# A change to a kernel

A Trainium2 kernel in Tile. Each change is traced through the code before it is run; then its result is given, and at the end why.

## The kernel

This version passes the check below.

~~~python
from contextlib import ExitStack
import concourse.bass as bass
import concourse.tile as tile
from concourse import mybir
from concourse._compat import with_exitstack
from concourse.masks import make_identity
F32 = mybir.dt.float32
AF = mybir.ActivationFunctionType
ALU = mybir.AluOpType
AX = mybir.AxisListType
PSUM = bass.MemoryType.PSUM
P = 128
NEG = -1.0e30
EPS = 1e-5
@with_exitstack
def decoder_kernel(
    ctx: ExitStack,
    tc: tile.TileContext,
    x: bass.AP,
    ctxT: bass.AP,
    latent_w: bass.AP,
    latent_b: bass.AP,
    wd_w: bass.AP,
    wd_b: bass.AP,
    out_w: bass.AP,
    out_b: bass.AP,
    wq: bass.AP,
    wk: bass.AP,
    wv: bass.AP,
    wo: bass.AP,
    gate_w: bass.AP,
    wg: bass.AP,
    wu: bass.AP,
    wd: bass.AP,
    ws_g: bass.AP,
    ws_u: bass.AP,
    ws_d: bass.AP,
    out: bass.AP,
):
    nc = tc.nc
    B, T, C = x.shape
    S2 = ctxT.shape[2]
    L = latent_w.shape[1]
    H = wd_w.shape[1] // L
    DH = wq.shape[1] // H
    E, _, F = wg.shape
    CAP = int(T * 2.0 / E)
    TC = T // P
    DC = C // P
    FC = F // P
    HG = 4
    NG = H // HG
    ZC = H * L // P
    QC = H * DH // P
    HB = min(16, B)
    BG = P // E
    BQ = P // CAP
    NBK = HB // BQ
    SBK = BG // BQ
    XW = C + E
    LM = 64
    LR = L - LM
    QSCALE = 1.0 / float(C // H) ** 0.5
    XSCALE = float(DH) ** -0.5
    assert TC == 2 and DC == 2 and B % HB == 0 and HB % BG == 0
    assert LR * NG == 32 and HG == 4 and DH == 64 and ZC == H * LM // P + 1 and QC == 2 * HG
    assert CAP == 32 and BG * E == P and BG % BQ == 0 and HB * CAP <= 512 and NBK == 4
    const = ctx.enter_context(tc.tile_pool(name="const", bufs=1))
    dram = ctx.enter_context(tc.tile_pool(name="dram", bufs=1, space=bass.MemoryType.DRAM))
    keep = ctx.enter_context(tc.tile_pool(name="keep", bufs=1))
    ps = ctx.enter_context(tc.tile_pool(name="ps", bufs=2, space=PSUM))
    ident = const.tile([P, P], F32, name="ident")
    make_identity(nc, ident)
    mask = const.tile([P, 2 * P], F32, name="mask")
    nc.gpsimd.memset(mask, 0.0)
    nc.gpsimd.affine_select(
        out=mask[:, P:],
        in_=mask[:, P:],
        compare_op=ALU.is_ge,
        fill=NEG,
        base=0,
        pattern=[[-1, P]],
        channel_multiplier=1,
    )
    rows_i = const.tile([P, 1], mybir.dt.int32, name="rows_i")
    nc.gpsimd.iota(rows_i, pattern=[[0, 1]], base=0, channel_multiplier=1)
    nc.vector.tensor_scalar(
        rows_i, rows_i, E.bit_length() - 1, BQ - 1, ALU.logical_shift_right, ALU.bitwise_and
    )
    row0 = const.tile([P, 1], F32, name="row0")
    nc.vector.tensor_copy(row0, rows_i)
    nc.vector.tensor_scalar(row0, row0, float(T), None, ALU.mult)
    mhalf = const.tile([P, TC], F32, name="mhalf")
    nc.gpsimd.memset(mhalf, -0.5)
    VW = LM + NG * (32 + LR)
    def bank(tag, shape, name):
        n = 1
        for s in shape[1:]:
            n *= s
        t = ps.tile([P, 512], F32, tag=tag, name=name)[: shape[0], :n]
        if len(shape) == 3:
            t = t.rearrange("p (a b) -> p a b", a=shape[1])
        return t
    def urgent():
        return tc.high_priority(offset=600)
    def layernorm(pool, dst, r, name):
        mv = pool.tile([P, TC, 2], F32, tag="mv", bufs=2, name=f"mv_{name}")
        rstd = pool.tile([P, TC], F32, tag="rstd", bufs=2, name=f"rstd_{name}")
        with urgent():
            for t in range(TC):
                st = pool.tile([P, 6], F32, tag="st", bufs=2, name=f"st_{name}_{t}")
                nc.vector.bn_stats(st, r[:, t, :])
                nc.vector.bn_aggr(mv[:, t, :], st)
            nc.vector.tensor_scalar(rstd, mv[:, :, 1], EPS, None, ALU.add)
            nc.gpsimd.tensor_tensor(rstd, rstd, mhalf, ALU.pow)
            for t in range(TC):
                nc.vector.tensor_scalar(
                    dst[:, t, :],
                    r[:, t, :],
                    mv[:, t, 0:1],
                    rstd[:, t : t + 1],
                    ALU.subtract,
                    ALU.mult,
                )
    def transposed(dst, src, name):
        turned = bank("t", [P, DC, T], name)
        for d in range(DC):
            for t in range(TC):
                nc.tensor.transpose(
                    turned[:, d, t * P : (t + 1) * P], src[:, t, d * P : (d + 1) * P], ident
                )
        with urgent():
            nc.vector.tensor_copy(dst, turned)
    def project(acc, pairs):
        n = len(pairs)
        for i, (lhsT, rhs) in enumerate(pairs):
            nc.tensor.matmul(acc, lhsT, rhs, start=(i == 0), stop=(i == n - 1))
    scs = [keep.tile([P, TC, BG, E], F32, name=f"sc_{g}") for g in range(B // BG)]
    offs = [keep.tile([P, SBK, E], mybir.dt.int32, name=f"offs_{g}") for g in range(B // BG)]
    xrows = [dram.tile([BQ * T, XW], F32, tag=f"rows{k}", name=f"rows_{k}") for k in range(B // BQ)]
    acc = [dram.tile([BQ * T, C], F32, tag=f"acc{k}", name=f"acc_{k}") for k in range(B // BQ)]
    x2ts = [dram.tile([P, DC, 2, T], F32, tag=f"x2t{k}", name=f"x2t_{k}") for k in range(B // 2)]
    def block_rows(s):
        return slice((s % BQ) * T, (s % BQ + 1) * T)
    cross_pools = ExitStack()
    cw = cross_pools.enter_context(tc.tile_pool(name="cw", bufs=1))
    ap = cross_pools.enter_context(tc.tile_pool(name="ca", bufs=2))
    self_pools = ExitStack()
    wp = self_pools.enter_context(tc.tile_pool(name="sw", bufs=1))
    sp = self_pools.enter_context(tc.tile_pool(name="sa", bufs=2))
    lat_sb = wp.tile([P, DC, L], F32, name="lat_sb")
    latb = wp.tile([L, 1], F32, name="latb")
    outb = wp.tile([P, C], F32, name="outb")
    wd_sb = wp.tile([P, DC, H * L], F32, name="wd_sb")
    wdb_sb = wp.tile([L, H], F32, name="wdb_sb")
    wdbs = wp.tile([P, ZC], F32, name="wdbs")
    ow_sb = wp.tile([P, ZC, C], F32, name="ow_sb")
    wq_sb = cw.tile([P, DC, H * DH], F32, name="wq_sb")
    wk_sb = cw.tile([P, DC, H * DH], F32, name="wk_sb")
    wv_sb = cw.tile([P, DC, H * DH], F32, name="wv_sb")
    wo_sb = cw.tile([P, QC, C], F32, name="wo_sb")
    gw_sb = cw.tile([P, DC, E], F32, name="gw_sb")
    v_bufs = [wp.tile([P, TC, VW], F32, name=f"v_{k}") for k in range(2)]
    for vb in v_bufs:
        nc.gpsimd.memset(vb, 0.0)
    def first_weights():
        nc.sync.dma_start(out=lat_sb, in_=latent_w.rearrange("(c p) l -> p c l", p=P))
        nc.sync.dma_start(out=latb, in_=latent_b.unsqueeze(1))
        by_head = wd_w.rearrange("(c p) (h l) -> p c h l", p=P, l=L)
        for d in range(DC):
            nc.scalar.dma_start(
                out=wd_sb[:, d, H * LM :].rearrange("p (h l) -> p h l", l=LR),
                in_=by_head[:, d, :, LM:],
            )
        for d in range(DC):
            nc.sync.dma_start(
                out=wd_sb[:, d, : H * LM].rearrange("p (h l) -> p h l", l=LM),
                in_=by_head[:, d, :, 0:LM],
            )
        nc.sync.dma_start(out=wdb_sb, in_=wd_b)
        for h in range(H):
            nc.scalar.dma_start(
                out=wdbs[h * LR : (h + 1) * LR, ZC - 1 : ZC], in_=wd_b[LM:, h : h + 1]
            )
        for odd in range(2):
            nc.vector.tensor_scalar(
                wdbs[odd * LM : (odd + 1) * LM, 0 : H // 2],
                wdb_sb[0:LM, :].rearrange("l (c two) -> l c two", two=2)[:, :, odd],
                QSCALE,
                None,
                ALU.mult,
            )
        nc.vector.tensor_scalar(
            wdbs[:, ZC - 1 : ZC], wdbs[:, ZC - 1 : ZC], QSCALE, None, ALU.mult
        )
        nc.sync.dma_start(out=outb, in_=out_b.partition_broadcast(P))
    def load_weights(pairs):
        for t, w in pairs:
            nc.sync.dma_start(out=t, in_=w.rearrange("(c p) n -> p c n", p=P))
    def out_weights():
        by_pair = out_w.rearrange("(c two l) d -> two l c d", two=2, l=L)
        for odd in range(2):
            nc.sync.dma_start(
                out=ow_sb[odd * LM : (odd + 1) * LM, 0 : ZC - 1, :], in_=by_pair[odd, 0:LM]
            )
        for h in range(H):
            lo = (h % HG) * 32 + (h // HG) * LR
            nc.sync.dma_start(
                out=ow_sb[lo : lo + LR, ZC - 1, :], in_=out_w[h * L + LM : (h + 1) * L, :]
            )
    states = [{} for _ in range(B)]
    def load(s):
        st = states[s]
        st["nm"] = f"{s}"
        st["x"] = sp.tile([P, TC, C], F32, tag="x", name=f"x_{s}")
        nc.sync.dma_start(out=st["x"], in_=x[s].rearrange("(t p) d -> p t d", p=P))
        st["c"] = ap.tile([P, DC, S2], F32, tag="c", bufs=3, name=f"c_{s}")
        nc.sync.dma_start(out=st["c"], in_=ctxT[s].rearrange("(c p) s -> p c s", p=P))
    def turn_x(s):
        st = states[s]
        st["xT"] = sp.tile([P, DC, T], F32, tag="xT", name=f"xT_{st['nm']}")
        transposed(st["xT"], st["x"], f"pxT_{st['nm']}")
        for t in range(TC):
            nc.gpsimd.tensor_tensor(st["x"][:, t, :], st["x"][:, t, :], outb, ALU.add)
    def keys(s):
        st = states[s]
        pk = bank("mm", [L, T], f"pk_{st['nm']}")
        project(pk, [(lat_sb[:, c, :], st["xT"][:, c, :]) for c in range(DC)])
        st["kT"] = sp.tile([L, T], F32, tag="kT", name=f"kT_{st['nm']}")
        with urgent():
            nc.scalar.activation(st["kT"], pk, AF.Identity, bias=latb)
    def values(s):
        st = states[s]
        pv = bank("t", [P, TC, L], f"pv_{st['nm']}")
        for t in range(TC):
            nc.tensor.transpose(
                pv[:, t, :], st["kT"][:, t * P : (t + 1) * P], ident[:L, :L]
            )
        v = v_bufs[s % 2]
        with urgent():
            nc.vector.tensor_copy(v[:, :, 0:LM], pv[:, :, 0:LM])
            nc.vector.tensor_copy(
                v[:, :, LM:].rearrange("p t (g k) -> p t g k", g=NG)[:, :, :, 0:LR],
                pv[:, :, LM:L].unsqueeze(2).to_broadcast([P, TC, NG, LR]),
            )
        st["v"] = v
    def query_rest(s):
        st = states[s]
        pq = bank("mm", [P, T], f"pq8_{st['nm']}")
        w0 = (ZC - 1) * P
        project(pq, [(wd_sb[:, d, w0 : w0 + P], st["xT"][:, d, :]) for d in range(DC)])
        st["q8"] = sp.tile([P, T], F32, tag="q8", name=f"q8_{st['nm']}")
        with urgent():
            nc.scalar.activation(
                st["q8"], pq, AF.Identity, bias=wdbs[:, ZC - 1 : ZC], scale=QSCALE
            )
    def queries(s, g):
        st = states[s]
        qT = sp.tile([L, HG, T], F32, tag="qT", bufs=2, name=f"qT_{st['nm']}_{g}")
        st["qT", g] = qT
        for j in range(HG):
            h = g * HG + j
            nc.sync.dma_start(
                out=qT[LM:L, j, :], in_=st["q8"][h * LR : (h + 1) * LR, :]
            )
        c0 = 2 * g
        pq = bank("mm", [P, 2, T], f"pq_{st['nm']}_{g}")
        for a in range(2):
            w0 = (c0 + a) * P
            project(
                pq[:, a, :],
                [(wd_sb[:, d, w0 : w0 + P], st["xT"][:, d, :]) for d in range(DC)],
            )
        by_pair = qT[0:LM].rearrange("l (a two) t -> l a two t", two=2)
        with urgent():
            for a in range(2):
                nc.scalar.activation(
                    by_pair[:, a, 0, :],
                    pq[0:LM, a, :],
                    AF.Identity,
                    bias=wdbs[0:LM, c0 + a : c0 + a + 1],
                    scale=QSCALE,
                )
            nc.vector.scalar_tensor_tensor(
                by_pair[:, :, 1, :],
                pq[LM:P],
                QSCALE,
                wdbs[LM:P, c0 : c0 + 2].unsqueeze(2).to_broadcast([LM, 2, T]),
                ALU.mult,
                ALU.add,
            )
    BANKS = ((0, (0, 1, 2, 3)), (1, (0, 1)), (1, (2, 3)))
    def scores(s, g, k):
        st = states[s]
        t, js = BANKS[k]
        n, width = len(js), (t + 1) * P
        nm = f"{st['nm']}_{g}_{k}"
        pS = bank("s", [P, n, width], f"pS_{nm}")
        for a, j in enumerate(js):
            nc.tensor.matmul(
                pS[:, a, :],
                st["qT", g][:, j, t * P : (t + 1) * P],
                st["kT"][:, 0:width],
                start=True,
                stop=True,
            )
        sm = sp.tile([P, n, width], F32, tag="sm", bufs=5, name=f"sm_{nm}")
        m = mask[:, 2 * P - width :]
        nc.vector.tensor_tensor(
            sm, pS, m.unsqueeze(1).to_broadcast([P, n, width]), ALU.add
        )
        nmax = ap.tile([P, n], F32, tag="nmax", bufs=8, name=f"nmax_{nm}")
        nc.vector.tensor_reduce(nmax, sm, AX.X, ALU.max, negate=True)
        softmax(st, ("sm", g, k), sm, sm, nmax, n, width, nm)
    def softmax(st, key, dst, src, nmax, n, width, nm):
        rs = ap.tile([P, n, 1], F32, tag="rs", bufs=8, name=f"rs_{nm}")
        for a in range(n):
            nc.scalar.activation(
                dst[:, a, :],
                src[:, a, :],
                AF.Exp,
                bias=nmax[:, a : a + 1],
                accum_out=rs[:, a, :],
            )
        nc.vector.reciprocal(rs, rs)
        nc.gpsimd.tensor_tensor(dst, dst, rs.to_broadcast([P, n, width]), ALU.mult)
        st[key] = dst
    def turn(s, g, k):
        st = states[s]
        nm = f"{st['nm']}_{g}_{k}"
        if k == 0:
            st["pt0", g] = sp.tile([P, HG, TC, P], F32, tag="pt0", bufs=NG, name=f"pt0_{nm}")
        if k == 2:
            st["pt1", g] = sp.tile([P, HG, P], F32, tag="pt1", bufs=NG, name=f"pt1_{nm}")
        pT = bank("t", [P, HG, P], f"pT_{nm}")
        for j in range(HG):
            if k == 0:
                block = st["sm", g, 0][:, j, :]
            else:
                block = st["sm", g, 1 + j // 2][:, j % 2, (k - 1) * P : k * P]
            nc.tensor.transpose(pT[:, j, :], block, ident)
        dst = st["pt1", g] if k == 2 else st["pt0", g][:, :, k, :]
        with urgent():
            if k == 1:
                nc.vector.tensor_copy(dst, pT)
            else:
                nc.scalar.copy(dst, pT)
    def moving(st, g, j, k):
        return st["pt1", g][:, j, :] if k else st["pt0", g][:, j].rearrange("p t q -> p (t q)")
    def weigh(s, g):
        st = states[s]
        if g == 0:
            st["zT"] = sp.tile([P, ZC, T], F32, tag="zT", bufs=1, name=f"zT_{st['nm']}")
        pz = bank("y", [P, HG // 2, T], f"pz_{st['nm']}_{g}")
        for a in range(HG // 2):
            for k in range(TC):
                for odd in range(2):
                    nc.tensor.matmul(
                        pz[odd * LM : (odd + 1) * LM, a, k * P :],
                        st["v"][:, k, 0:LM],
                        moving(st, g, 2 * a + odd, k),
                        start=(k == 0),
                        stop=(k == TC - 1),
                    )
        dst = st["zT"][:, 2 * g : 2 * g + 2, :]
        with urgent():
            if g % 2:
                nc.vector.tensor_copy(dst, pz)
            else:
                nc.scalar.copy(dst, pz)
    def weigh_rest(s):
        st = states[s]
        pzr = bank("y", [P, T], f"pzr_{st['nm']}")
        for g in range(NG):
            for k in range(TC):
                for j in range(HG):
                    nc.tensor.matmul(
                        pzr[j * 32 : (j + 1) * 32, k * P :],
                        st["v"][:, k, LM + 32 * g : LM + 32 * (g + 1)],
                        moving(st, g, j, k),
                        start=(g == 0 and k == 0),
                        stop=(g == NG - 1 and k == TC - 1),
                    )
        with urgent():
            nc.scalar.copy(st["zT"][:, ZC - 1, :], pzr)
    def latent_out(s):
        st = states[s]
        po = bank("mm", [P, TC, C], f"po_{st['nm']}")
        for t in range(TC):
            project(
                po[:, t, :],
                [(st["zT"][:, c, t * P : (t + 1) * P], ow_sb[:, c, :]) for c in range(ZC)],
            )
        r1 = ap.tile([P, TC, C], F32, tag="r", name=f"r1_{st['nm']}")
        with urgent():
            nc.vector.tensor_tensor(r1, po, st["x"], ALU.add)
        st["x1"] = ap.tile([P, TC, C], F32, tag="x1", name=f"x1_{st['nm']}")
        layernorm(ap, st["x1"], r1, f"1_{st['nm']}")
    def turn_x1(s):
        st = states[s]
        st["x1T"] = ap.tile([P, DC, T], F32, tag="xnT", bufs=1, name=f"x1T_{st['nm']}")
        transposed(st["x1T"], st["x1"], f"px1T_{st['nm']}")
    def cross_keys(s, n):
        st = states[s]
        if n == 0:
            st["kxT"] = ap.tile([P, QC, S2], F32, tag="kxT", name=f"kxT_{st['nm']}")
        pkx = bank("mm", [P, 4, S2], f"pkx_{st['nm']}_{n}")
        for c in range(4):
            w0 = (4 * n + c) * P
            project(
                pkx[:, c, :],
                [(wk_sb[:, d, w0 : w0 + P], st["c"][:, d, :]) for d in range(DC)],
            )
        with urgent():
            nc.scalar.copy(st["kxT"][:, 4 * n : 4 * n + 4, :], pkx)
    def cross_values(s, n):
        st = states[s]
        if n == 0:
            st["vx"] = ap.tile([S2, H, DH], F32, tag="vx", bufs=1, name=f"vx_{st['nm']}")
        pvx = bank("mm", [S2, 512], f"pvx_{st['nm']}_{n}")
        project(
            pvx,
            [(st["c"][:, d, :], wv_sb[:, d, n * 512 : (n + 1) * 512]) for d in range(DC)],
        )
        with urgent():
            nc.scalar.copy(
                st["vx"][:, n * (H // 2) : (n + 1) * (H // 2), :],
                pvx.rearrange("p (h k) -> p h k", k=DH),
            )
    def cross_queries(s, c0, c):
        st = states[s]
        if c == 0:
            st["qxT", c0] = ap.tile([P, HG, T], F32, tag="qxT", name=f"qxT_{st['nm']}_{c0}")
        pqx = bank("mm", [P, 2, T], f"pqx_{st['nm']}_{c0 + c}")
        for a in range(2):
            w0 = (c0 + c + a) * P
            project(
                pqx[:, a, :],
                [(wq_sb[:, d, w0 : w0 + P], st["x1T"][:, d, :]) for d in range(DC)],
            )
        dst = st["qxT", c0][:, c : c + 2, :]
        with urgent():
            if c:
                nc.vector.tensor_scalar(dst, pqx, XSCALE, None, ALU.mult)
            else:
                nc.scalar.mul(dst, pqx, XSCALE)
    def cross_scores(s, c0, t):
        st = states[s]
        nm = f"{st['nm']}_{c0}_{t}"
        pLs = [bank("s", [P, HG, S2], f"pL_{nm}_{odd}") for odd in range(2)]
        for j in range(HG):
            for odd in range(2):
                rows = slice(odd * DH, (odd + 1) * DH)
                nc.tensor.matmul(
                    pLs[odd][:, j, :],
                    st["qxT", c0][rows, j, t * P : (t + 1) * P],
                    st["kxT"][rows, c0 + j, :],
                    start=True,
                    stop=True,
                )
        for odd, pL in enumerate(pLs):
            om = f"x{nm}_{odd}"
            nmax = ap.tile([P, HG], F32, tag="nmax", bufs=8, name=f"nmax_{om}")
            nc.vector.tensor_reduce(nmax, pL, AX.X, ALU.max, negate=True)
            sm = ap.tile([P, HG, S2], F32, tag="xsm", bufs=4, name=f"xsm_{om}")
            softmax(st, ("xsm", c0, t, odd), sm, pL, nmax, HG, S2, om)
    def cross_turn(s, c0, t, odd):
        st = states[s]
        nm = f"{st['nm']}_{c0}_{t}_{odd}"
        if t == 0:
            st["xpt", c0, odd] = ap.tile(
                [S2, HG, T], F32, tag=f"xpt{odd}", bufs=1, name=f"xpt_{nm}"
            )
        pT = bank("t", [S2, HG, P], f"pxT_{nm}")
        for j in range(HG):
            nc.tensor.transpose(pT[:, j, :], st["xsm", c0, t, odd][:, j, :], ident)
        dst = st["xpt", c0, odd][:, :, t * P : (t + 1) * P]
        with urgent():
            if odd:
                nc.scalar.copy(dst, pT)
            else:
                nc.vector.tensor_copy(dst, pT)
    def cross_weigh(s, c0):
        st = states[s]
        if c0 == 0:
            st["cxT"] = ap.tile([P, QC, T], F32, tag="cxT", bufs=1, name=f"cxT_{st['nm']}")
        for j0 in range(0, HG, 2):
            pc = bank("y", [P, 2, T], f"pc_{st['nm']}_{c0}_{j0}")
            for a in range(2):
                for odd in range(2):
                    nc.tensor.matmul(
                        pc[odd * DH : (odd + 1) * DH, a, :],
                        st["vx"][:, 2 * (c0 + j0 + a) + odd, :],
                        st["xpt", c0, odd][:, j0 + a, :],
                        start=True,
                        stop=True,
                    )
            dst = st["cxT"][:, c0 + j0 : c0 + j0 + 2, :]
            with urgent():
                if j0:
                    nc.scalar.copy(dst, pc)
                else:
                    nc.vector.tensor_copy(dst, pc)
    def cross_out(s):
        st = states[s]
        po2 = bank("mm", [P, TC, C], f"po2_{st['nm']}")
        for t in range(TC):
            project(
                po2[:, t, :],
                [(st["cxT"][:, c, t * P : (t + 1) * P], wo_sb[:, c, :]) for c in range(QC)],
            )
        r2 = ap.tile([P, TC, C], F32, tag="r", name=f"r2_{st['nm']}")
        with urgent():
            nc.vector.tensor_tensor(r2, po2, st["x1"], ALU.add)
        st["x2"] = ap.tile([P, TC, XW], F32, tag="x2", name=f"x2_{st['nm']}")
        layernorm(ap, st["x2"][:, :, 0:C], r2, f"2_{st['nm']}")
    def turn_x2(s):
        st = states[s]
        st["x2T"] = ap.tile([P, DC, T], F32, tag="xnT", bufs=1, name=f"x2T_{st['nm']}")
        transposed(st["x2T"], st["x2"][:, :, 0:C], f"px2T_{st['nm']}")
        nc.sync.dma_start(out=x2ts[s // 2][:, :, s % 2, :], in_=st["x2T"])
    def route(s):
        st = states[s]
        nm = st["nm"]
        pg = bank("y", [P, TC, E], f"pg_{nm}")
        for t in range(TC):
            project(
                pg[:, t, :],
                [(st["x2T"][:, d, t * P : (t + 1) * P], gw_sb[:, d, :]) for d in range(DC)],
            )
        gmax = ap.tile([P, TC], F32, tag="gmax", name=f"gmax_{nm}")
        nc.vector.tensor_reduce(gmax, pg, AX.X, ALU.max, negate=True)
        ge = ap.tile([P, TC, E], F32, tag="gexp", name=f"gexp_{nm}")
        gsum = ap.tile([P, TC, 1], F32, tag="gsum", name=f"gsum_{nm}")
        for t in range(TC):
            nc.scalar.activation(
                ge[:, t, :],
                pg[:, t, :],
                AF.Exp,
                bias=gmax[:, t : t + 1],
                accum_out=gsum[:, t, :],
            )
        nc.vector.reciprocal(gsum, gsum)
        score = scs[s // BG][:, :, s % BG, :]
        nc.vector.tensor_tensor(score, ge, gsum.to_broadcast([P, TC, E]), ALU.mult)
        nc.gpsimd.tensor_copy(st["x2"][:, :, C:], score)
        nc.sync.dma_start(
            out=xrows[s // BQ][block_rows(s), :].rearrange("(t p) d -> p t d", p=P), in_=st["x2"]
        )
        nc.sync.dma_start(
            out=acc[s // BQ][block_rows(s), :].rearrange("(t p) d -> p t d", p=P),
            in_=st["x2"][:, :, 0:C],
        )
        states[s] = {}
    def select(g):
        sc = scs[g]
        pst = bank("t", [P, T], f"pst_{g}")
        for t in range(TC):
            nc.tensor.transpose(
                pst[:, t * P : (t + 1) * P], sc[:, t].rearrange("p b e -> p (b e)"), ident
            )
        left = ap.tile([P, T], F32, tag="left", bufs=1, name=f"left_{g}")
        with urgent():
            nc.vector.tensor_copy(left, pst)
        idx = ap.tile([P, CAP], mybir.dt.uint32, tag="idx", bufs=1, name=f"idx_{g}")
        for k in range(CAP // 8):
            best = ap.tile([P, 8], F32, tag="best", name=f"best_{g}_{k}")
            nc.vector.max(best, left)
            nc.vector.max_index(idx[:, k * 8 : (k + 1) * 8], best, left)
            if k < CAP // 8 - 1:
                nc.vector.match_replace(
                    out=left, in_to_replace=best, in_values=left, imm_value=-1.0
                )
        at = ap.tile([P, CAP], F32, tag="at", bufs=2, name=f"at_{g}")
        nc.vector.tensor_copy(at, idx)
        nc.vector.tensor_scalar(at, at, row0, None, ALU.add)
        ats[g] = at
    def place(g):
        pat = bank("t", [CAP, BG, E], f"pat_{g}")
        nc.tensor.transpose(pat.rearrange("c b e -> c (b e)"), ats.pop(g), ident)
        for q in range(BQ):
            for k in range(SBK):
                nc.vector.tensor_copy(
                    offs[g][q * CAP : (q + 1) * CAP, k, :], pat[:, k * BQ + q, :]
                )
    ats = {}
    def run(step, s, *args):
        if 0 <= s < B:
            step(s, *args)
    def first_section(n):
        run(scores, n, 0, 0)
        run(scores, n, 0, 1)
        run(turn, n - 1, 3, 0)
        run(turn, n - 1, 3, 1)
        run(scores, n, 0, 2)
        run(turn, n - 1, 3, 2)
        run(cross_turn, n - 2, 4, 1, 0)
        run(queries, n, 1)
        run(cross_turn, n - 2, 4, 1, 1)
        run(weigh, n - 1, 3)
        run(weigh_rest, n - 1)
        run(cross_weigh, n - 2, 4)
        run(latent_out, n - 1)
        run(load, n + 1)
        run(cross_out, n - 2)
        run(turn_x1, n - 1)
        run(cross_values, n - 1, 0)
        run(cross_queries, n - 1, 0, 0)
        run(cross_queries, n - 1, 0, 2)
        run(cross_values, n - 1, 1)
        run(cross_scores, n - 1, 0, 0)
        run(cross_queries, n - 1, 4, 0)
        run(cross_queries, n - 1, 4, 2)
    with tc.manual_schedule(engines={mybir.EngineType.PE}):
        load(0)
        first_weights()
        turn_x(0)
        keys(0)
        query_rest(0)
        queries(0, 0)
        values(0)
        for n in range(B):
            first_section(n)
            if n == 0:
                load_weights([(wk_sb, wk)])
                out_weights()
                load_weights([(wv_sb, wv), (wq_sb, wq), (wo_sb, wo), (gw_sb, gate_w)])
            run(scores, n, 1, 0)
            run(scores, n, 1, 1)
            run(turn, n, 0, 0)
            run(turn, n, 0, 1)
            run(scores, n, 1, 2)
            run(turn, n, 0, 2)
            run(queries, n, 2)
            run(cross_scores, n - 1, 0, 1)
            run(turn_x2, n - 2)
            run(weigh, n, 0)
            run(route, n - 2)
            run(cross_turn, n - 1, 0, 0, 0)
            run(cross_turn, n - 1, 0, 0, 1)
            run(cross_keys, n, 0)
            run(scores, n, 2, 0)
            run(scores, n, 2, 1)
            run(turn, n, 1, 0)
            run(turn, n, 1, 1)
            run(scores, n, 2, 2)
            run(turn, n, 1, 2)
            run(queries, n, 3)
            run(cross_scores, n - 1, 4, 0)
            run(turn_x, n + 1)
            run(weigh, n, 1)
            run(cross_turn, n - 1, 0, 1, 0)
            run(cross_turn, n - 1, 0, 1, 1)
            run(keys, n + 1)
            run(query_rest, n + 1)
            run(cross_weigh, n - 1, 0)
            run(scores, n, 3, 0)
            run(scores, n, 3, 1)
            run(turn, n, 2, 0)
            run(turn, n, 2, 1)
            run(scores, n, 3, 2)
            run(turn, n, 2, 2)
            run(values, n + 1)
            run(queries, n + 1, 0)
            run(cross_scores, n - 1, 4, 1)
            run(cross_turn, n - 1, 4, 0, 0)
            run(cross_turn, n - 1, 4, 0, 1)
            run(weigh, n, 2)
            run(cross_keys, n, 1)
            if n - 2 >= BG and (n - 2) % BG == 0:
                place((n - 2) // BG - 1)
            if n - 2 >= 0 and (n - 1) % BG == 0:
                select((n - 2) // BG)
        first_section(B)
    self_pools.close()
    expert_pools = ExitStack()
    fw = expert_pools.enter_context(tc.tile_pool(name="fw", bufs=1))
    fp = expert_pools.enter_context(tc.tile_pool(name="fp", bufs=2))
    wsg_sb = fw.tile([P, DC, F], F32, name="wsg_sb")
    wsu_sb = fw.tile([P, DC, F], F32, name="wsu_sb")
    wsd_sb = fw.tile([P, FC, C], F32, name="wsd_sb")
    cols = HB * CAP
    assert cols == 2 * T
    class Expert:
        def __init__(self, part, e):
            self.e = e
            self.nm = f"{part}_{e}"
            self.blocks = range(part * NBK, (part + 1) * NBK)
        def rows(self, b):
            at = offs[b // SBK][:, b % SBK, self.e : self.e + 1]
            return bass.IndirectOffsetOnAxis(ap=at, axis=0)
        def load(self):
            e = self.e
            self.wg = fp.tile([P, DC, F], F32, tag="wg", name=f"wg_{self.nm}")
            nc.sync.dma_start(out=self.wg, in_=wg[e].rearrange("(c p) f -> p c f", p=P))
            self.wu = fp.tile([P, DC, F], F32, tag="wu", name=f"wu_{self.nm}")
            nc.sync.dma_start(out=self.wu, in_=wu[e].rearrange("(c p) f -> p c f", p=P))
            self.wd = fp.tile([P, FC, C], F32, tag="wd", name=f"wd_{self.nm}")
            nc.sync.dma_start(out=self.wd, in_=wd[e].rearrange("(c p) d -> p c d", p=P))
            self.xe = fp.tile([P, NBK, XW], F32, tag="xe", bufs=3, name=f"xe_{self.nm}")
            for k, b in enumerate(self.blocks):
                nc.gpsimd.indirect_dma_start(
                    out=self.xe[:, k, :], out_offset=None, in_=xrows[b], in_offset=self.rows(b)
                )
        def turn(self):
            self.xT = fp.tile([P, DC, cols], F32, tag="xeT", bufs=3, name=f"xeT_{self.nm}")
            for d in range(DC):
                px = bank("t", [P, cols], f"px_{self.nm}_{d}")
                for k in range(NBK):
                    nc.tensor.transpose(
                        px[:, k * P : (k + 1) * P], self.xe[:, k, d * P : (d + 1) * P], ident
                    )
                with urgent():
                    if d % 2:
                        nc.scalar.copy(self.xT[:, d, :], px)
                    else:
                        nc.vector.tensor_copy(self.xT[:, d, :], px)
        def begin(self):
            pass
        def down(self):
            eo = fp.tile([P, NBK, C], F32, tag="eo", bufs=2, name=f"eo_{self.nm}")
            for k0 in range(0, NBK, 2):
                pd = bank("s", [P, 2, C], f"pd_{self.nm}_{k0}")
                for k in range(2):
                    tok = slice((k0 + k) * P, (k0 + k + 1) * P)
                    project(
                        pd[:, k, :], [(self.hT[:, j, tok], self.wd[:, j, :]) for j in range(FC)]
                    )
                for k in range(2):
                    score = self.xe[:, k0 + k, C + self.e : C + self.e + 1]
                    if k % 2:
                        nc.scalar.activation(eo[:, k0 + k, :], pd[:, k, :], AF.Copy, scale=score)
                    else:
                        nc.vector.tensor_scalar(
                            eo[:, k0 + k, :], pd[:, k, :], score, None, ALU.mult
                        )
                yield
            for k, b in enumerate(self.blocks):
                nc.gpsimd.indirect_dma_start(
                    out=acc[b],
                    out_offset=self.rows(b),
                    in_=eo[:, k, :],
                    in_offset=None,
                    compute_op=ALU.add,
                )
    class Shared:
        wg, wu, wd = wsg_sb, wsu_sb, wsd_sb
        def __init__(self, pair):
            self.pair = pair
            self.nm = f"s{pair}"
        def load(self):
            if self.pair == 0:
                nc.sync.dma_start(out=wsg_sb, in_=ws_g.rearrange("(c p) f -> p c f", p=P))
                nc.sync.dma_start(out=wsu_sb, in_=ws_u.rearrange("(c p) f -> p c f", p=P))
                nc.sync.dma_start(out=wsd_sb, in_=ws_d.rearrange("(c p) d -> p c d", p=P))
            self.xT = fp.tile([P, DC, cols], F32, tag="xeT", bufs=3, name=f"fx2T_{self.nm}")
            nc.sync.dma_start(out=self.xT, in_=x2ts[self.pair].rearrange("p c i t -> p c (i t)"))
        def turn(self):
            pass
        def begin(self):
            self.backs = []
            for s in (2 * self.pair, 2 * self.pair + 1):
                back = fp.tile([P, TC, C], F32, tag="back", bufs=4, name=f"back_{s}")
                rows = acc[s // BQ][block_rows(s), :]
                nc.sync.dma_start(out=back, in_=rows.rearrange("(t p) d -> p t d", p=P))
                self.backs.append(back)
        def down(self):
            for i, back in enumerate(self.backs):
                s = 2 * self.pair + i
                po = bank("s", [P, TC, C], f"pfo_{s}")
                for t in range(TC):
                    tok = slice(i * T + t * P, i * T + (t + 1) * P)
                    project(
                        po[:, t, :], [(self.hT[:, j, tok], self.wd[:, j, :]) for j in range(FC)]
                    )
                nc.vector.tensor_tensor(back, po, back, ALU.add)
                layernorm(fp, back, back, f"3_{s}")
                nc.sync.dma_start(out=out[s].rearrange("(t p) d -> p t d", p=P), in_=back)
                yield
    def gated(unit):
        unit.hT = fp.tile([P, FC, cols], F32, tag="hT", name=f"hT_{unit.nm}")
        for j in range(FC):
            f = slice(j * P, (j + 1) * P)
            pg = bank("mm", [P, cols], f"pg_{unit.nm}_{j}")
            project(pg, [(unit.wg[:, d, f], unit.xT[:, d, :]) for d in range(DC)])
            yield
            pu = bank("y", [P, cols], f"pu_{unit.nm}_{j}")
            project(pu, [(unit.wu[:, d, f], unit.xT[:, d, :]) for d in range(DC)])
            gl = fp.tile([P, cols], F32, tag="gl", name=f"gl_{unit.nm}_{j}")
            nc.scalar.activation(gl, pg, AF.Gelu)
            nc.vector.tensor_tensor(unit.hT[:, j, :], gl, pu, ALU.mult)
            yield
    def feed_forward():
        units = []
        for part in range(B // HB):
            units += [Expert(part, e) for e in range(E)]
            units += [Shared(pair) for pair in range(part * HB // 2, (part + 1) * HB // 2)]
        units[0].load()
        units[1].load()
        units[0].turn()
        yield
        for u, unit in enumerate(units):
            unit.begin()
            yield from gated(unit)
            if u + 1 < len(units):
                units[u + 1].turn()
            yield from unit.down()
            if u + 2 < len(units):
                units[u + 2].load()
    work = feed_forward()
    def fill(stretches):
        for _ in range(stretches):
            next(work)
    last = B - 1
    with tc.manual_schedule(engines={mybir.EngineType.PE}):
        cross_scores(last, 0, 1)
        turn_x2(last - 1)
        fill(2)
        route(last - 1)
        for odd in range(2):
            cross_turn(last, 0, 0, odd)
        fill(1)
        cross_scores(last, 4, 0)
        for odd in range(2):
            cross_turn(last, 0, 1, odd)
        fill(2)
        cross_weigh(last, 0)
        cross_scores(last, 4, 1)
        for odd in range(2):
            cross_turn(last, 4, 0, odd)
        fill(4)
        for odd in range(2):
            cross_turn(last, 4, 1, odd)
        fill(1)
        cross_weigh(last, 4)
        fill(1)
        cross_out(last)
        fill(3)
        turn_x2(last)
        fill(1)
        route(last)
        fill(3)
        select(B // BG - 1)
        fill(8)
        place(B // BG - 1)
        for _ in work:
            pass
    expert_pools.close()
    cross_pools.close()
def kernel(**inputs):
    import numpy as _np
    import concourse.bacc as _bacc
    import concourse.tile as _tile
    from concourse import mybir as _mybir
    from concourse.bass_utils import run_bass_kernel_spmd as _run
    a = {k: _np.asarray(v) for k, v in inputs.items()}
    C = a["x"].shape[2]
    laid_out = {
        "x": a["x"],
        "ctxT": a["ctx_1024"].transpose(0, 2, 1),
        "latent_w": a["L0_attn_latent_w"],
        "latent_b": a["L0_attn_latent_b"],
        "wd_w": a["L0_attn_Wd_w"].transpose(1, 0, 2).reshape(C, -1),
        "wd_b": a["L0_attn_Wd_b"].T,
        "out_w": a["L0_attn_out_w"],
        "out_b": a["L0_attn_out_b"],
        "wq": a["L0_xattn_Wq"].reshape(C, -1),
        "wk": a["L0_xattn_Wk"].reshape(C, -1),
        "wv": a["L0_xattn_Wv"].reshape(C, -1),
        "wo": a["L0_xattn_Wo"].reshape(-1, C),
        "gate_w": a["L0_ffn_gate_w"].T,
        "wg": a["L0_ffn_Wg"].transpose(0, 2, 1),
        "wu": a["L0_ffn_Wu"].transpose(0, 2, 1),
        "wd": a["L0_ffn_Wd"].transpose(0, 2, 1),
        "ws_g": a["L0_ffn_Ws_g"].T,
        "ws_u": a["L0_ffn_Ws_u"].T,
        "ws_d": a["L0_ffn_Ws_d"].T,
    }
    nc = _bacc.Bacc("TRN2", target_bir_lowering=False, num_devices=1)
    arrays, args = {}, []
    for name, v in laid_out.items():
        v = _np.ascontiguousarray(v)
        arrays[f"in_{name}_dram"] = v
        args.append(
            nc.dram_tensor(
                f"in_{name}_dram", v.shape, _mybir.dt.from_np(v.dtype), kind="ExternalInput"
            ).ap()
        )
    args.append(
        nc.dram_tensor("out_0_dram", a["x"].shape, _mybir.dt.float32, kind="ExternalOutput").ap()
    )
    with _tile.TileContext(nc) as tc:
        decoder_kernel(tc, *args)
    r = _run(nc, [arrays], core_ids=[0])
    return r.results[0]["out_0_dram"]
~~~

## The check

Each version is built for the chip and then run in the instruction-level simulator with its race detector on. The run must end, and the outputs must be finite and agree with the reference within bounds. A version can fail by a data race, a semaphore race, a deadlock, NaN or inf, wrong values, a read of memory that it has not written, or a refusal by the build. The simulator fills memory that was never written with NaN and refuses most reads of bytes that still belong to an earlier tile. Tile gives a tile its slot at its first write; tiles of one tag take their slots in the order in which the code first writes them, while other ready work may be reordered; a deadlock over slots is found when the kernel is built.

## Change 1, to the kernel above

~~~diff
--- before.py
+++ after.py
@@ -104,16 +104,17 @@
     def urgent():
         return tc.high_priority(offset=600)
     def layernorm(pool, dst, r, name):
-        mv = pool.tile([P, TC, 2], F32, tag="mv", bufs=2, name=f"mv_{name}")
-        rstd = pool.tile([P, TC], F32, tag="rstd", bufs=2, name=f"rstd_{name}")
-        with urgent():
-            for t in range(TC):
+        n = r.shape[1]
+        mv = pool.tile([P, n, 2], F32, tag="mv", bufs=2, name=f"mv_{name}")
+        rstd = pool.tile([P, n], F32, tag="rstd", bufs=2, name=f"rstd_{name}")
+        with urgent():
+            for t in range(n):
                 st = pool.tile([P, 6], F32, tag="st", bufs=2, name=f"st_{name}_{t}")
                 nc.vector.bn_stats(st, r[:, t, :])
                 nc.vector.bn_aggr(mv[:, t, :], st)
             nc.vector.tensor_scalar(rstd, mv[:, :, 1], EPS, None, ALU.add)
-            nc.gpsimd.tensor_tensor(rstd, rstd, mhalf, ALU.pow)
-            for t in range(TC):
+            nc.gpsimd.tensor_tensor(rstd, rstd, mhalf[:, 0:n], ALU.pow)
+            for t in range(n):
                 nc.vector.tensor_scalar(
                     dst[:, t, :],
                     r[:, t, :],
@@ -164,24 +165,28 @@
     for vb in v_bufs:
         nc.gpsimd.memset(vb, 0.0)
     def first_weights():
-        nc.sync.dma_start(out=lat_sb, in_=latent_w.rearrange("(c p) l -> p c l", p=P))
-        nc.sync.dma_start(out=latb, in_=latent_b.unsqueeze(1))
+        rest = dram.tile([H, LR], F32, tag="rest", name="rest")
+        nc.scalar.dma_start(out=rest, in_=wd_b[LM:, :].rearrange("l h -> h l"))
         by_head = wd_w.rearrange("(c p) (h l) -> p c h l", p=P, l=L)
         for d in range(DC):
             nc.scalar.dma_start(
                 out=wd_sb[:, d, H * LM :].rearrange("p (h l) -> p h l", l=LR),
                 in_=by_head[:, d, :, LM:],
             )
+        nc.sync.dma_start(out=lat_sb, in_=latent_w.rearrange("(c p) l -> p c l", p=P))
+        nc.sync.dma_start(out=latb, in_=latent_b.unsqueeze(1))
         for d in range(DC):
             nc.sync.dma_start(
                 out=wd_sb[:, d, : H * LM].rearrange("p (h l) -> p h l", l=LM),
                 in_=by_head[:, d, :, 0:LM],
             )
+        nc.sync.dma_start(
+            out=wdbs[:, ZC - 1 : ZC], in_=rest.rearrange("h l -> (h l)").unsqueeze(1)
+        )
         nc.sync.dma_start(out=wdb_sb, in_=wd_b)
-        for h in range(H):
-            nc.scalar.dma_start(
-                out=wdbs[h * LR : (h + 1) * LR, ZC - 1 : ZC], in_=wd_b[LM:, h : h + 1]
-            )
+        nc.vector.tensor_scalar(
+            wdbs[:, ZC - 1 : ZC], wdbs[:, ZC - 1 : ZC], QSCALE, None, ALU.mult
+        )
         for odd in range(2):
             nc.vector.tensor_scalar(
                 wdbs[odd * LM : (odd + 1) * LM, 0 : H // 2],
@@ -190,20 +195,15 @@
                 None,
                 ALU.mult,
             )
-        nc.vector.tensor_scalar(
-            wdbs[:, ZC - 1 : ZC], wdbs[:, ZC - 1 : ZC], QSCALE, None, ALU.mult
-        )
-        nc.sync.dma_start(out=outb, in_=out_b.partition_broadcast(P))
     def load_weights(pairs):
         for t, w in pairs:
             nc.sync.dma_start(out=t, in_=w.rearrange("(c p) n -> p c n", p=P))
-    def out_weights():
+    def out_weights(part):
         by_pair = out_w.rearrange("(c two l) d -> two l c d", two=2, l=L)
-        for odd in range(2):
-            nc.sync.dma_start(
-                out=ow_sb[odd * LM : (odd + 1) * LM, 0 : ZC - 1, :], in_=by_pair[odd, 0:LM]
-            )
-        for h in range(H):
+        nc.sync.dma_start(
+            out=ow_sb[part * LM : (part + 1) * LM, 0 : ZC - 1, :], in_=by_pair[part, 0:LM]
+        )
+        for h in range(part * H // 2, (part + 1) * H // 2):
             lo = (h % HG) * 32 + (h // HG) * LR
             nc.sync.dma_start(
                 out=ow_sb[lo : lo + LR, ZC - 1, :], in_=out_w[h * L + LM : (h + 1) * L, :]
@@ -601,15 +601,16 @@
         run(weigh_rest, n - 1)
         run(cross_weigh, n - 2, 4)
         run(latent_out, n - 1)
+    def first_section_rest(n):
         run(load, n + 1)
         run(cross_out, n - 2)
+        run(cross_values, n - 1, 0)
+        run(cross_values, n - 1, 1)
         run(turn_x1, n - 1)
-        run(cross_values, n - 1, 0)
         run(cross_queries, n - 1, 0, 0)
         run(cross_queries, n - 1, 0, 2)
-        run(cross_values, n - 1, 1)
+        run(cross_queries, n - 1, 4, 0)
         run(cross_scores, n - 1, 0, 0)
-        run(cross_queries, n - 1, 4, 0)
         run(cross_queries, n - 1, 4, 2)
     with tc.manual_schedule(engines={mybir.EngineType.PE}):
         load(0)
@@ -621,10 +622,12 @@
         values(0)
         for n in range(B):
             first_section(n)
+            first_section_rest(n)
             if n == 0:
+                nc.sync.dma_start(out=outb, in_=out_b.partition_broadcast(P))
                 load_weights([(wk_sb, wk)])
-                out_weights()
-                load_weights([(wv_sb, wv), (wq_sb, wq), (wo_sb, wo), (gw_sb, gate_w)])
+            if n == 1:
+                load_weights([(wo_sb, wo), (gw_sb, gate_w)])
             run(scores, n, 1, 0)
             run(scores, n, 1, 1)
             run(turn, n, 0, 0)
@@ -639,6 +642,8 @@
             run(cross_turn, n - 1, 0, 0, 0)
             run(cross_turn, n - 1, 0, 0, 1)
             run(cross_keys, n, 0)
+            if n == 0:
+                out_weights(0)
             run(scores, n, 2, 0)
             run(scores, n, 2, 1)
             run(turn, n, 1, 0)
@@ -654,6 +659,9 @@
             run(keys, n + 1)
             run(query_rest, n + 1)
             run(cross_weigh, n - 1, 0)
+            if n == 0:
+                load_weights([(wv_sb, wv)])
+                out_weights(1)
             run(scores, n, 3, 0)
             run(scores, n, 3, 1)
             run(turn, n, 2, 0)
@@ -667,6 +675,8 @@
             run(cross_turn, n - 1, 4, 0, 1)
             run(weigh, n, 2)
             run(cross_keys, n, 1)
+            if n == 0:
+                load_weights([(wq_sb, wq)])
             if n - 2 >= BG and (n - 2) % BG == 0:
                 place((n - 2) // BG - 1)
             if n - 2 >= 0 and (n - 1) % BG == 0:
@@ -773,9 +783,13 @@
                     project(
                         po[:, t, :], [(self.hT[:, j, tok], self.wd[:, j, :]) for j in range(FC)]
                     )
-                nc.vector.tensor_tensor(back, po, back, ALU.add)
-                layernorm(fp, back, back, f"3_{s}")
-                nc.sync.dma_start(out=out[s].rearrange("(t p) d -> p t d", p=P), in_=back)
+                rows = out[s].rearrange("(t p) d -> p t d", p=P)
+                parts = [slice(0, TC)] if s < B - 1 else [slice(t, t + 1) for t in range(TC)]
+                for part in parts:
+                    half = back[:, part, :]
+                    nc.vector.tensor_tensor(half, po[:, part, :], half, ALU.add)
+                    layernorm(fp, half, half, f"3_{s}_{part.start}")
+                    nc.sync.dma_start(out=rows[:, part, :], in_=half)
                 yield
     def gated(unit):
         unit.hT = fp.tile([P, FC, cols], F32, tag="hT", name=f"hT_{unit.nm}")
@@ -796,6 +810,7 @@
             units += [Expert(part, e) for e in range(E)]
             units += [Shared(pair) for pair in range(part * HB // 2, (part + 1) * HB // 2)]
         units[0].load()
+        yield
         units[1].load()
         units[0].turn()
         yield
@@ -812,7 +827,9 @@
         for _ in range(stretches):
             next(work)
     last = B - 1
-    with tc.manual_schedule(engines={mybir.EngineType.PE}):
+    with tc.manual_schedule(engines={mybir.EngineType.PE, mybir.EngineType.Pool}):
+        fill(1)
+        first_section_rest(B)
         cross_scores(last, 0, 1)
         turn_x2(last - 1)
         fill(2)
~~~

### Trace

1. The hunks in diff order.
- `layernorm`: `n = r.shape[1]` replaces TC in `mv`, `rstd`, `mhalf[:, 0:n]` and both loops.
- `first_weights`: adds the DRAM tile `rest` [H, LR], one DMA into it and one from it into `wdbs[:, ZC-1:ZC]`. The per-head DMAs go, the QSCALE multiply moves up, `lat_sb` and `latb` loads move down, and the `outb` load is removed.
- `out_weights(part)`: half of `ow_sb` per call.
- `first_section` is split. The rest moves into `first_section_rest`, with `cross_values` before `turn_x1` and `cross_queries(4, 0)` before `cross_scores(0, 0)`.
- Main loop: the `outb` load now stands under `if n == 0` after the first section, and the other weight loads are spread over n = 0 and n = 1.
- `Shared.down`: the last block is finished in two halves.
- `feed_forward`: one extra `yield` after `units[0].load()`.
- Final block: Pool joins the manual schedule, and `fill(1)` and `first_section_rest(B)` are placed there.

2. Constants. QC = 8 with DH = 64 gives H = 16. NG = 4, LR = 32/4 = 8, L = 72, ZC = 9. CAP = 32 and T = 256 give E = 16, BG = 8, BQ = 4, NBK = 4, SBK = 2.

3. `layernorm` with n = 1: `half` is [P, 1, C], `mv` is [P, 1, 2], `mv[:, :, 1]` is [P, 1], and `mhalf[:, 0:1]` is [P, 1]. The Pool power op has all three operands [P, 1] in SBUF. For n = 2 nothing changes. Tag slots are sized to the larger shape. Closed.

4. `rest`: `wd_b[LM:, :]` is [8, 16], turned to [16, 8], matching `rest`. Flattened "(h l)" it has 128 elements, and partition h*8 + l receives head h, latent 64 + l, the same place as the old `wdbs[h * LR : (h + 1) * LR]`. The second DMA reads what the first wrote on another queue, which queue order would not cover. The completion semaphore does, and `rest` is a pool tile, so the dependence is tracked. The QSCALE multiply follows in program order, over column 8 only, and the `odd` multiplies write columns 0 to 7. Closed.

5. `outb`. Who writes it before its first read? The old line `nc.sync.dma_start(out=outb, in_=out_b.partition_broadcast(P))` closed `first_weights()`. In the new text that function has no write of `outb`. The only remaining write is in the loop under `if n == 0`, after `first_section(0)` and `first_section_rest(0)`.

6. The readers of `outb`: `turn_x` ends with `nc.gpsimd.tensor_tensor(st["x"][:, t, :], st["x"][:, t, :], outb, ALU.add)` for t = 0, 1. No hunk alters `turn_x`. It is called for s = 0 in the prelude: `load(0)`, `first_weights()`, `turn_x(0)`, `keys(0)`, `query_rest(0)`, `queries(0, 0)`, `values(0)`, and only then `for n in range(B)`. Trip n = 0 reaches the DMA after that prelude, so both adds of block 0 come ahead of the sole write in program order.

7. Could the scheduler lift the DMA ahead of the adds? Dependencies follow traced order: the adds are readers recorded first, so the later DMA is a write after a read and must wait for them. Reordering applies only to independent ready work. The manual schedule of PE in this block does not matter, since the adds are on Pool and the DMA on SP. `outb` also has no slot at the moment of the adds, because a slot comes with the first write. Does another write to `outb` exist? `wp.tile([P, C], ...)` only declares it, and the memsets cover `mask`, `mhalf` and `v_bufs`. So the read in `turn_x(0)` finds bytes nothing has written. From block 1 on, `run(turn_x, n + 1)` in trip 0 comes after the DMA and is sound.

8. Remaining weight loads. `wk_sb`: `cross_keys(0, 0)` follows its load in trip 0. `ow_sb`: both parts (heads 0-7 and 8-15) are written in trip 0, and the first `latent_out(0)` is in trip 1. `wv_sb` and `wq_sb`: loaded in trip 0, read in trip 1. `wo_sb` and `gw_sb`: loaded in trip 1 after the first section, and `cross_out(0)` and `route(0)` are in trip 2. All written first. `outb` alone is late.

9. Reordering in `first_section_rest`. `vx` has bufs=1, and its old tile is last read by `cross_weigh(n-2, 4)`, still in `first_section(n)` ahead of it. `qxT` has two slots; both tiles of block n-2 finish with `cross_scores(n-2, 4, 1)` in trip n-1, so taking both for block n-1 at once fits. `xnT` with bufs=1: x2T of block n-3 is read by `route(n-3)` in trip n-1, then x1T(n-1) is used up by `cross_queries(n-1, 4, 2)` before `turn_x2(n-2)`. No slot cycle.

10. The tail. `first_section_rest(B)` runs after `self_pools.close()`. `load(B+1)` is skipped, and `cross_out`, `turn_x1`, `cross_values`, `cross_queries` and `cross_scores` use `ap`, `cw` and PSUM only. `latent_out(B-1)`, which needs `ow_sb` and `x`, stays in `first_section(B)`. The first `fill(1)` meets the new yield after `units[0].load()`, so later fills keep their positions. Its gathers use `offs[0]` and `offs[1]`. The original order already placed this load before the final `place`, so these depend on `place(0)` and `place(1)` in the loop, which needs B of at least 32; B is not printed. With Pool in program order, each gather needs only earlier work. No cycle shows.

11. Weighing. The remaining changes close. The `outb` read by `turn_x(0)` precedes the only write of that tile on every schedule, near the very start. Whether it surfaces as the simulator's refusal, as a build complaint about a tile with no slot, or as NaN carried through block 0, the fault itself is a read of never-written memory. The forecast is failure of that kind.

Verdict before the run: it reads memory that it has not written, or goes out of bounds (chance of passing: 3 in 100).

### Result

The version read memory that it had not written, or went out of bounds.

~~~text
RuntimeError: Attempt to read data for sbuf tensor outb_138 (id: 21) accessed memory that's uninitialized
~~~

## Trying a fix

Steps 5 to 7 found this fault: `outb_138` is their tile `outb`, still uninitialized when `turn_x(0)` adds it. A repair can put its load before that call; the prelude slot after `first_weights()` keeps the load behind all the weights issued there in traced order.

~~~diff
--- before.py
+++ after.py
@@ -616,4 +616,5 @@
         load(0)
         first_weights()
+        nc.sync.dma_start(out=outb, in_=out_b.partition_broadcast(P))
         turn_x(0)
         keys(0)
@@ -625,5 +626,4 @@
             first_section_rest(n)
             if n == 0:
-                nc.sync.dma_start(out=outb, in_=out_b.partition_broadcast(P))
                 load_weights([(wk_sb, wk)])
             if n == 1:
~~~

The load now precedes both adds of block 0 in program order, so each add depends on its completion, and later blocks read the same written tile. No tile, slot or space total is added. What remains open is a fault hidden by the early stop, chiefly in the final block, where Pool now keeps program order beside the new yield. Its gathers and power ops need only earlier work, so a pass is likely. Chance of passing: 92 in 100.

The patched version passed the check.

The run confirms that loading `outb` before `turn_x(0)` ends the uninitialized read, and the whole check passed; the patched version was not run on a chip. The patch cures the fault, since block 0's adds now wait for the load. It gives up the later `outb` load, one part of the change. The other hunks ran only together, so none is proven alone. The printed code shows no other late load.

## Why change 1 failed

The rule comes from the message and the stated check: memory never written may not be read by an instruction such as these adds. A tracked dependence can hold a reader only behind writes traced before it. Before the change, the load that closed `first_weights()` supplied that write.

On a chip (not run) the adds would take whatever bytes lie in that SBUF region instead of `out_b`. `latent_out` carries block 0's `st["x"]` into `r1`, so by the code the output would be wrong unless those bytes happened to equal `out_b`.

The trace in hindsight. The forecast was right. Steps 5 to 7 decided it: one remaining write, a reader in the prelude, and a load that must wait for the earlier readers. Step 11 left open how the fault would surface; the message settles that the build went through and the simulator refused the read.

Step 10 is false in a detail. It says the moved calls "use `ap`, `cw` and PSUM only". `turn_x1` also reads `ident`, and `layernorm` in `cross_out` reads `mhalf`, both from `const`. That pool stays open past `self_pools.close()`, so the conclusion stands.

Step 8 is false in a detail as well. It gives the two parts of `ow_sb` as heads 0-7 and 8-15. That split holds only for chunk `ZC - 1`; in chunks 0 to `ZC - 2`, `by_pair[part, 0:LM]` takes the even heads for part 0 and the odd heads for part 1. Both parts are still written in trip 0, so the conclusion stands.

Step 10's need for B of at least 32 recounts correctly: `place(1)` falls in trip 18, and B is a multiple of 16. The failing run stopped at `outb`. Its build went through, though, and a deadlock over slots would have been found there, so step 9 is right that no slot cycle exists. The patched version keeps the other hunks and passed, which agrees with the conclusions of steps 8 to 10.

To carry over. When the write that first fills a tile is moved later, list every reader of that tile, including helpers called in the prelude before the loop, and check that the write is traced before the first of them.
